# A change to a kernel

A Trainium2 kernel in Tile for eight cores. Each change is traced through the code before it is run; then its result is given, and at the end why.

## The inputs

From the reference program:

~~~python
kernel_name = 'mk_seq_preln_d1_jaxref_r8_90b794'
~~~

The reference program's inputs, by name, type and shape, before any split over the cores:

~~~text
L0_attn_x: bfloat16 [4, 1024, 128]
L0_attn_wq: bfloat16 [128, 128]
L0_attn_w_down: bfloat16 [128, 64]
L0_attn_wk_up: bfloat16 [64, 128]
L0_attn_wv_up: bfloat16 [64, 128]
L0_attn_wo: bfloat16 [128, 128]
L0_ffn_gate_w: bfloat16 [8, 128]
L0_ffn_gate_k: bfloat16 [8, 128, 512]
L0_ffn_up_k: bfloat16 [8, 128, 512]
L0_ffn_down_k: bfloat16 [8, 512, 128]
L0_ffn_sh_gate: bfloat16 [128, 256]
L0_ffn_sh_up: bfloat16 [128, 256]
L0_ffn_sh_down: bfloat16 [256, 128]
~~~

## The kernel

This version passes the check below.

~~~python
import numpy as np
import ml_dtypes
from concourse import mybir, bass
BF = mybir.dt.bfloat16
F32 = mybir.dt.float32
I32 = mybir.dt.int32
ACT = mybir.ActivationFunctionType
ALU = mybir.AluOpType
AX = mybir.AxisListType
B, T, E, H, D = 4, 1024, 128, 16, 8
NE, F, FS = 8, 512, 256
EPS = 1e-5
SCALE = float(1.0 / np.sqrt(D))
def input_shard_spec():
    return {"L0_attn_x": (("core_a", "core_b"), None, None)}
def _rope():
    inv = 1.0 / 10000.0 ** (np.arange(0, D, 2, dtype=np.float32) / D)
    ang = np.outer(np.arange(T, dtype=np.float32), inv)
    e = np.arange(E)
    cos = np.cos(ang)[:, (e % D) // 2].T
    sin = np.sin(ang)[:, (e % D) // 2].T * np.where(e % 2 == 0, -1.0, 1.0)[:, None]
    kt = np.stack([cos, sin], axis=1)
    qt = []
    for s in range(2):
        cols = (8 * np.arange(128)[:, None] + 4 * s + np.arange(4)[None, :]).reshape(-1)
        qt.append(kt[:, :, cols])
    return kt.astype(ml_dtypes.bfloat16), np.stack(qt).astype(ml_dtypes.bfloat16)
def _consts():
    c = np.zeros((128, 320), np.float32)
    c[:, 0:128] = np.eye(128)
    key, q = np.arange(128)[:, None], np.arange(64)[None, :]
    c[:, 128:192] = (key // 32) <= (q // 16)
    c[:, 192:256] = c[:, 128:192]
    for h in range(16):
        c[8 * h:8 * h + 8, 256 + h] = 1.0
    return c.astype(ml_dtypes.bfloat16)
def kernel(tc, ins, outs):
    nc = tc.nc
    x, out = ins["L0_attn_x"], outs[0]
    wq, wd = ins["L0_attn_wq"], ins["L0_attn_w_down"]
    wk, wv, wo = ins["L0_attn_wk_up"], ins["L0_attn_wv_up"], ins["L0_attn_wo"]
    gw, gk, uk, dk = ins["L0_ffn_gate_w"], ins["L0_ffn_gate_k"], ins["L0_ffn_up_k"], ins["L0_ffn_down_k"]
    sg, su, sd = ins["L0_ffn_sh_gate"], ins["L0_ffn_sh_up"], ins["L0_ffn_sh_down"]
    kt_np, qt_np = _rope()
    ropek_d = nc.inline_tensor(kt_np, name="ropek_tab")
    ropeq_d = nc.inline_tensor(qt_np, name="ropeq_tab")
    cst_d = nc.inline_tensor(_consts(), name="cst_tab")
    id32_d = nc.inline_tensor(np.eye(128, dtype=np.float32), name="id32_tab")
    with tc.sbuf_pool(name="w", bufs=1) as W, tc.sbuf_pool(name="wk", bufs=2) as K, \
            tc.psum_pool(name="ps", bufs=1) as PS:
        def ps2(name, dtype=F32, shape=None):
            return PS.tile(shape or [128, 1024], dtype, tag="s", bufs=2, name=name)
        def pst(name, dtype=F32, shape=None):
            return PS.tile(shape or [128, 512], dtype, tag="t", bufs=2, name=name)
        zt = W.tile([128, 512], BF, name="zt")
        nc.gpsimd.memset(zt[:], 0.0)
        epst = W.tile([128, 1], F32, name="epst")
        nc.vector.memset(epst[:], EPS)
        wsq = W.tile([128, 1], F32, name="wsq")
        nc.scalar.activation(wsq[:], epst[:], ACT.Sqrt, bias=epst[:])
        xt = W.tile([128, 2, 4, E], BF, name="xt")
        xr = x[0].rearrange("(hh p i) e -> hh p (i e)", i=4, hh=2)
        nc.sync.dma_start(out=xt[:, 0].rearrange("p i e -> p (i e)"), in_=xr[0])
        cst = W.tile([128, 320], BF, name="cst")
        nc.sync.dma_start(out=cst[:], in_=cst_d[:])
        wd_s = W.tile([E, 64], BF, name="wd_s")
        nc.scalar.dma_start(out=wd_s[:], in_=wd[:])
        wkv_s = W.tile([64, 2, E], BF, name="wkv_s")
        nc.scalar.dma_start(out=wkv_s[:, 0], in_=wk[:])
        nc.scalar.dma_start(out=wkv_s[:, 1], in_=wv[:])
        wq2 = W.tile([E, 2, E], BF, name="wq2")
        nc.sync.dma_start(out=wq2[:, 0], in_=wq[:])
        s4_pe = nc.tensor.snap((nc.tensor.partition_id() & 1) * 4)
        ropek = W.tile([128, 2, T], BF, name="ropek")
        nc.sync.dma_start(out=ropek[:, :, 0:256], in_=ropek_d[:, :, 0:256])
        nc.sync.dma_start(out=xt[:, 1].rearrange("p i e -> p (i e)"), in_=xr[1])
        pid = nc.sync.partition_id()
        s_sp = nc.sync.snap(pid & 1)
        ropeq = W.tile([128, 2, 512], BF, name="ropeq")
        for hf in range(2):
            nc.sync.dma_start(out=ropeq[:, :, 256 * hf:256 * hf + 256], in_=ropeq_d[:][s_sp][:, :, 256 * hf:256 * hf + 256])
        nc.sync.dma_start(out=ropek[:, :, 256:], in_=ropek_d[:, :, 256:])
        wo_s = W.tile([E, E], BF, name="wo_s")
        nc.sync.dma_start(out=wo_s[:], in_=wo[:])
        id32 = W.tile([128, 128], F32, name="id32")
        nc.sync.dma_start(out=id32[:], in_=id32_d[:])
        gw_s = W.tile([NE, E], BF, name="gw_s")
        nc.sync.dma_start(out=gw_s[:], in_=gw[:])
        xo = W.tile([128, 2, 2 * E], BF, name="xo")
        xov = x[0].rearrange("(hf p s rho j) e -> s rho p hf (j e)", hf=2, p=64, s=2, rho=2)
        for rho in range(2):
            nc.sync.dma_start(out=xo[64 * rho:64 * rho + 64], in_=xov[s_sp, rho])
        sgu_s = W.tile([E, 2, FS], BF, name="sgu_s")
        nc.sync.dma_start(out=sgu_s[:, 0], in_=sg[:])
        nc.sync.dma_start(out=sgu_s[:, 1], in_=su[:])
        sd_s = W.tile([128, 2, E], BF, name="sd_s")
        nc.sync.dma_start(out=sd_s[:], in_=sd[:].rearrange("(p c) d -> p c d", c=2))
        gk_s = W.tile([E, NE, F], BF, name="gk_s")
        uk_s = W.tile([E, NE, F], BF, name="uk_s")
        dk_s = W.tile([128, NE, 4, E], BF, name="dk_s")
        for e0 in range(0, NE, 4):
            nc.sync.dma_start(out=gk_s[:, e0:e0 + 4], in_=gk[e0:e0 + 4].rearrange("n d f -> d n f"))
            nc.sync.dma_start(out=uk_s[:, e0:e0 + 4], in_=uk[e0:e0 + 4].rearrange("n d f -> d n f"))
            nc.sync.dma_start(out=dk_s[:, e0:e0 + 4], in_=dk[e0:e0 + 4].rearrange("n (p c) d -> p n c d", c=4))
        ident = cst[:, 0:128]
        dmask = cst[:, 128:256]
        hm = W.tile([128, H], F32, name="hm")
        nc.gpsimd.tensor_copy(out=hm[:], in_=cst[:, 256:272])
        va = W.tile([128, 8, H, 9], BF, name="va")
        nc.gpsimd.memset(va[:, :, :, 8:9], 1.0)
        for k in range(1):
            warm = ps2("warm")
            for m in range(5):
                nc.tensor.matmul(warm[:, 512 * (m % 2):512 * (m % 2) + 512], lhsT=zt[:, 0:128], rhs=zt[:], start=True, stop=True)
        def newton(eng, r, t1, v):
            eng.tensor_scalar(out=t1.bitcast(I32), in0=v.bitcast(I32), scalar1=1, scalar2=None, op0=ALU.logical_shift_right)
            eng.tensor_scalar(out=r.bitcast(I32), in0=t1.bitcast(I32), scalar1=-1.0, scalar2=float(0x5f3759df), op0=ALU.mult, op1=ALU.add)
            for _ in range(3):
                eng.tensor_tensor(out=t1, in0=r, in1=r, op=ALU.mult)
                eng.scalar_tensor_tensor(out=t1, in0=t1, scalar=-0.5, in1=v, op0=ALU.mult, op1=ALU.mult)
                eng.scalar_tensor_tensor(out=r, in0=t1, scalar=1.5, in1=r, op0=ALU.add, op1=ALU.mult)
        def swap_pairs(eng, dst, src):
            d3 = dst.rearrange("k (n two) -> k n two", two=2)
            s3 = src.rearrange("k (n two) -> k n two", two=2)
            for a in range(2):
                if eng is nc.scalar:
                    eng.copy(out=d3[:, :, a], in_=s3[:, :, 1 - a])
                else:
                    eng.tensor_copy(out=d3[:, :, a], in_=s3[:, :, 1 - a])
        swap_pairs(nc.gpsimd, wq2[:, 1], wq2[:, 0])
        wdT_ps = ps2("wdT_ps", BF, [128, 2048])
        nc.tensor.transpose(wdT_ps[0:64, 0:128], wd_s[:], ident)
        wdT = W.tile([64, E], BF, name="wdT")
        nc.scalar.copy(out=wdT[:], in_=wdT_ps[0:64, 0:128])
        wc_ps = ps2("wc_ps")
        nc.tensor.matmul(wc_ps[:, 0:256], lhsT=wdT[:], rhs=wkv_s[:].rearrange("l a e -> l (a e)"), start=True, stop=True)
        wk2 = W.tile([E, 2, E], BF, name="wk2")
        wvc = W.tile([E, E], BF, name="wvc")
        nc.scalar.copy(out=wk2[:, 0], in_=wc_ps[:, 0:128])
        swap_pairs(nc.scalar, wk2[:, 1], wc_ps[:, 0:128])
        nc.scalar.copy(out=wvc[:], in_=wc_ps[:, 128:256])
        mv = W.tile([128, 2, 4, 2], F32, name="mv")
        rs = W.tile([128, 2, 4], F32, name="rs")
        xn = W.tile([128, 2, 4, E], BF, name="xn")
        xnT = W.tile([E, 128, 8], BF, name="xnT")
        xnf = xnT[:].rearrange("e p i -> e (p i)")
        wex = W.tile([128, 1], F32, name="wex")
        def ln1(hh):
            st = W.tile([128, 4, 6], F32, name=f"st{hh}")
            for i in range(4):
                nc.vector.bn_stats(out=st[:, i], in_=xt[:, hh, i])
            for i in range(4):
                nc.vector.bn_aggr(out=mv[:, hh, i], in_=st[:, i])
            if hh == 0:
                sd = W.tile([128, 4], F32, name="sd")
                nc.scalar.activation(sd[:], mv[:, 0, :, 1], ACT.Sqrt, bias=epst[:])
                nc.scalar.activation(wex[:], sd[:, 0:1], ACT.Exp, scale=-1.0)
                nc.vector.reciprocal(rs[:, 0], sd[:])
            else:
                v1 = W.tile([128, 4], F32, name="v1")
                t1 = W.tile([128, 4], F32, name="t1")
                nc.gpsimd.tensor_scalar_add(v1[:], mv[:, 1, :, 1], EPS)
                newton(nc.vector, rs[:, 1], t1[:], v1[:])
            pt = pst("pt", BF, [128, 1024])
            ptv = pt[:, 0:512].rearrange("e (i p) -> e i p", i=4)
            xh = xnf[:, 512 * hh:512 * hh + 512].rearrange("e (p i) -> e p i", i=4)
            for i in range(4):
                nc.vector.tensor_scalar(out=xn[:, hh, i], in0=xt[:, hh, i], scalar1=mv[:, hh, i, 0:1], scalar2=rs[:, hh, i:i + 1],
                                  op0=ALU.subtract, op1=ALU.mult)
                nc.tensor.transpose(ptv[:, i], xn[:, hh, i], ident)
                if hh == 0 and i == 1:
                    nc.scalar.copy(out=xh[:, :, i - 1:i + 1], in_=ptv[:, i - 1:i + 1].rearrange("e i p -> e p i"))
                if hh == 0 and i == 3:
                    nc.vector.tensor_copy(out=xh[:, :, i - 1:i + 1], in_=ptv[:, i - 1:i + 1].rearrange("e i p -> e p i"))
            if hh == 1:
                nc.vector.tensor_copy(out=xh[:], in_=ptv[:].rearrange("e i p -> e p i"))
        qm = W.tile([128, 2, H, 256], BF, name="qm")
        qT = W.tile([128, 512], BF, name="qT")
        kT = W.tile([128, T], BF, name="kT")
        def proj_q(hf, ps):
            q_ps = ps("q_ps")
            for a in range(2):
                nc.tensor.matmul(q_ps[:, 256 * a:256 * a + 256], lhsT=wq2[:, a],
                                 rhs=xnT[:, 64 * hf:64 * hf + 64, bass.ds(s4_pe, 4)], start=True, stop=True)
            tmp = K.tile([128, 2, 256], BF, name="rtmp")
            nc.vector.tensor_tensor(out=tmp[:], in0=q_ps[:, 0:512].rearrange("e (a n) -> e a n", a=2),
                                    in1=ropeq[:, :, 256 * hf:256 * hf + 256], op=ALU.mult)
            nc.vector.tensor_tensor(out=qT[:, 256 * hf:256 * hf + 256], in0=tmp[:, 0], in1=tmp[:, 1], op=ALU.add)
        def mask_q(hf, h, eng):
            dst, src, sc = qm[:, hf, h], qT[:, 256 * hf:256 * hf + 256], hm[:, h:h + 1]
            if eng is nc.scalar:
                nc.scalar.activation(dst, src, ACT.Copy, scale=sc)
            else:
                eng.tensor_scalar_mul(dst, src, sc)
        def proj_k(lo, n, ps):
            sl = slice(lo, lo + n)
            k_ps = ps("k_ps")
            for a in range(2):
                nc.tensor.matmul(k_ps[:, n * a:n * a + n], lhsT=wk2[:, a], rhs=xnf[:, sl], start=True, stop=True)
            tmp = K.tile([128, 2, n], BF, name=f"rtmp{n}")
            nc.vector.tensor_tensor(out=tmp[:], in0=k_ps[:, 0:2 * n].rearrange("e (a n) -> e a n", a=2),
                                    in1=ropek[:, :, sl], op=ALU.mult)
            nc.vector.tensor_tensor(out=kT[:, sl], in0=tmp[:, 0], in1=tmp[:, 1], op=ALU.add)
        def proj_v(c, ps):
            v_ps = ps("v_ps")
            for t in (2 * c, 2 * c + 1):
                nc.tensor.matmul(v_ps[:, 128 * (t % 2):128 * (t % 2) + 128], lhsT=xnf[:, 128 * t:128 * t + 128], rhs=wvc[:],
                                 start=True, stop=True)
            nc.vector.tensor_copy(out=va[:, 2 * c:2 * c + 2, :, 0:8],
                                  in_=v_ps[:, 0:256].rearrange("k (t h d) -> k t h d", t=2, d=8))
        def emit_tile(hf, o_ps, pieces):
            s_ps = ps2("s_ps")
            off = 0
            locs = []
            for (pair, t) in pieces:
                q0 = max(0, 64 * t - 256 * hf)
                n = 256 - q0
                for b in range(2):
                    nc.tensor.matmul(s_ps[:, 512 * b + off:512 * b + off + n], lhsT=kT[:, 128 * t:128 * t + 128],
                                     rhs=qm[:, hf, 2 * pair + b, q0:256], start=True, stop=True)
                locs.append((pair, t, off, q0, n))
                off += n
            p_sb = K.tile([128, 2, 512], BF, name="p_sb", bufs=6)
            nc.scalar.activation(p_sb[:, :, 0:off], s_ps[:].rearrange("k (b n) -> k b n", b=2)[:, :, 0:off], ACT.Exp, scale=SCALE)
            dst = [(o, n) for (pair, t, o, q0, n) in locs if t >= 4 * hf]
            if dst:
                if len(dst) == 4:
                    pd = p_sb[:].rearrange("k b (c n) -> k b c n", n=256)[:, :, :, 0:128]
                    md = dmask
                else:
                    step = dst[1][0] - dst[0][0]
                    assert all(o == step * k for k, (o, n) in enumerate(dst))
                    pd = p_sb[:].rearrange("k b (c n) -> k b c n", n=step)[:, :, 0:len(dst), 0:64]
                    md = dmask[:, 0:64]
                sh = [128, 2, pd.shape[2], pd.shape[3]]
                nc.vector.tensor_tensor(out=pd, in0=pd, in1=md.unsqueeze(1).unsqueeze(1).to_broadcast(sh), op=ALU.mult)
            todo = []
            for (pair, t, o, q0, n) in locs:
                for b in range(2):
                    for m in range(2):
                        c0 = 128 * m - q0
                        if c0 <= -128:
                            continue
                        lo = max(c0, 0)
                        todo.append((lo - c0, m, 2 * pair + b, b, o + lo, t))
            todo.sort(key=lambda z: -z[0])
            for (p0, m, h, b, lo, t) in todo:
                nc.tensor.matmul(o_ps[p0:128, 144 * m + 9 * h:144 * m + 9 * h + 9], lhsT=p_sb[:, b, lo:lo + 128 - p0],
                                 rhs=va[:, t, h], start=False, stop=False, skip_group_check=True)
        def o_tile(name):
            o_ps = PS.tile([128, 512], F32, tag="o", bufs=1, name=name)
            nc.tensor.matmul(o_ps[:, 0:288], lhsT=zt[:, 0:128], rhs=zt[:, 0:288], start=True, stop=False, skip_group_check=True)
            return o_ps
        gT = W.tile([E, NE], F32, name="gT")
        def transition(hf, o_ps, y_ps):
            ov = o_ps[:, 0:288].rearrange("p (m h n) -> p m h n", m=2, n=9)
            rden = W.tile([128, 2, H], F32, name=f"rden{hf}")
            an = W.tile([128, 2, H, D], BF, name=f"an{hf}")
            aT_ps = pst("aT_ps", BF, [128, 1024])
            for m in range(2):
                nc.vector.reciprocal(rden[:, m], ov[:, m, :, 8])
            for m in range(2):
                nc.vector.tensor_tensor(out=an[:, m], in0=ov[:, m, :, 0:8], in1=rden[:, m].unsqueeze(2).to_broadcast([128, H, D]), op=ALU.mult)
                nc.tensor.transpose(aT_ps[:, 128 * m:128 * m + 128], an[:, m].rearrange("p h d -> p (h d)"), ident)
            aT = W.tile([E, 2, 2, 64], BF, name=f"aT{hf}")
            nc.vector.tensor_copy(out=aT[:], in_=aT_ps[:, 0:256].rearrange("e (p rho j) -> e j rho p", rho=2, j=2))
            nc.tensor.matmul(y_ps[:, 0:256], lhsT=ident, rhs=xo[:, hf], start=True, stop=False, skip_group_check=True)
            for j in range(2):
                nc.tensor.matmul(y_ps[:, 128 * j:128 * j + 128], lhsT=aT[:, j].rearrange("e rho p -> e (rho p)"), rhs=wo_s[:],
                                 start=False, stop=False, skip_group_check=True)
            st2 = W.tile([128, 2, 6], F32, name=f"st2{hf}")
            mv2 = W.tile([128, 2, 2], F32, name=f"mv2{hf}")
            for j in range(2):
                nc.vector.bn_stats(out=st2[:, j], in_=y_ps[:, 128 * j:128 * j + 128])
            for j in range(2):
                nc.vector.bn_aggr(out=mv2[:, j], in_=st2[:, j])
            v = W.tile([128, 2], F32, name=f"v{hf}")
            r = W.tile([128, 2], F32, name=f"r{hf}")
            t1 = W.tile([128, 2], F32, name=f"t1{hf}")
            nc.vector.tensor_scalar_add(v[:], mv2[:, :, 1], EPS)
            newton(nc.vector, r[:], t1[:], v[:])
            xn2 = W.tile([128, 2, E], F32, name=f"xn2{hf}")
            x2_ps = pst("x2_ps")
            for j in range(2):
                nc.vector.tensor_scalar(out=xn2[:, j], in0=y_ps[:, 128 * j:128 * j + 128], scalar1=mv2[:, j, 0:1], scalar2=r[:, j:j + 1],
                                        op0=ALU.subtract, op1=ALU.mult)
                nc.tensor.transpose(x2_ps[:, 128 * j:128 * j + 128], xn2[:, j], id32[:])
            x2f = W.tile([E, 256], F32, name=f"x2f{hf}")
            x2b = W.tile([E, 256], BF, name=f"x2b{hf}")
            nc.vector.tensor_copy(out=x2f[:], in_=x2_ps[:, 0:256])
            nc.vector.tensor_copy(out=x2b[:], in_=x2_ps[:, 0:256])
            lg_ps = pst("lg_ps")
            for j in range(2):
                nc.tensor.matmul(lg_ps[:, NE * j:NE * j + NE], lhsT=x2f[:, 128 * j:128 * j + 128], rhs=gT[:], start=True, stop=True)
            lg = W.tile([128, 2, NE], F32, name=f"lg{hf}")
            nc.vector.tensor_copy(out=lg[:], in_=lg_ps[:, 0:16].rearrange("p (j n) -> p j n", j=2))
            top = W.tile([128, 2, 8], F32, name=f"top{hf}")
            for j in range(2):
                nc.vector.max(out=top[:, j], in_=lg[:, j])
            z = W.tile([128, 2, NE], F32, name=f"z{hf}")
            th = W.tile([128, 2, NE], F32, name=f"th{hf}")
            ex = W.tile([128, 2, NE], F32, name=f"ex{hf}")
            nc.vector.tensor_tensor(out=z[:], in0=top[:, :, 0:1].to_broadcast([128, 2, NE]), in1=lg[:], op=ALU.subtract)
            nc.scalar.activation(th[:], z[:], ACT.Tanh, scale=0.5)
            nc.vector.tensor_scalar_add(z[:], th[:], 1.0)
            nc.vector.reciprocal(z[:], z[:])
            nc.vector.scalar_tensor_tensor(out=ex[:], in0=th[:], scalar=1.0, in1=z[:], op0=ALU.subtract, op1=ALU.mult)
            den = W.tile([128, 2], F32, name=f"den{hf}")
            nc.vector.reduce_sum(out=den[:], in_=ex[:], axis=AX.X)
            nc.vector.reciprocal(den[:], den[:])
            msk = W.tile([128, 2, NE], F32, name=f"msk{hf}")
            nc.vector.tensor_tensor(out=msk[:], in0=lg[:], in1=top[:, :, 1:2].to_broadcast([128, 2, NE]), op=ALU.is_ge)
            nc.vector.tensor_tensor(out=msk[:], in0=msk[:], in1=ex[:], op=ALU.mult)
            cw = W.tile([128, 2, NE], BF, name=f"cw{hf}")
            nc.vector.tensor_tensor(out=cw[:], in0=msk[:], in1=den[:].unsqueeze(2).to_broadcast([128, 2, NE]), op=ALU.mult)
            xc = W.tile([E, NE, 256], BF, name=f"xc{hf}")
            xnb = W.tile([128, 2, E], BF, name=f"xnb{hf}")
            nc.gpsimd.tensor_copy(out=xnb[:], in_=xn2[:])
            dg = W.tile([128, 2, NE, 128], BF, name=f"dg{hf}")
            for g in range(2):
                for j in range(2):
                    nc.gpsimd.tensor_tensor(out=dg[:, j, 4 * g:4 * g + 4], in0=ident.unsqueeze(1).to_broadcast([128, 4, 128]),
                                            in1=cw[:, j, 4 * g:4 * g + 4].unsqueeze(2).to_broadcast([128, 4, 128]), op=ALU.mult)
                for n2 in range(2):
                    xc_ps = pst("xc_ps")
                    for n1 in range(2):
                        for j in range(2):
                            n = 4 * g + 2 * n2 + n1
                            nc.tensor.matmul(xc_ps[:, 256 * n1 + 128 * j:256 * n1 + 128 * j + 128], lhsT=xnb[:, j], rhs=dg[:, j, n],
                                             start=True, stop=True)
                    n = 4 * g + 2 * n2
                    if hf == 0:
                        nc.vector.tensor_copy(out=xc[:, n:n + 2].rearrange("e n t -> e (n t)"), in_=xc_ps[:])
                    else:
                        nc.scalar.copy(out=xc[:, n:n + 2].rearrange("e n t -> e (n t)"), in_=xc_ps[:])
            return x2b, xc
        nblk = [0]
        def ffn_block(y_ps, gws, uws, dws, x2, ux):
            nblk[0] += 1
            if nblk[0] % 3 == 0:
                g_ps = pst("g_ps")[:]
                u_ps = pst("u_ps")[:]
            else:
                gu = ps2("gu")
                g_ps, u_ps = gu[:, 0:512], gu[:, 512:1024]
            for c in range(2):
                nc.tensor.matmul(g_ps[:, 256 * c:256 * c + 256], lhsT=gws[c], rhs=x2, start=True, stop=True)
            for c in range(2):
                nc.tensor.matmul(u_ps[:, 256 * c:256 * c + 256], lhsT=uws[c], rhs=ux, start=True, stop=True)
            sl = K.tile([128, 512], BF, name="sl", bufs=3)
            nc.scalar.activation(sl[:], g_ps, ACT.Silu)
            a = K.tile([128, 512], BF, name="a", bufs=4)
            nc.vector.tensor_tensor(out=a[:], in0=u_ps, in1=sl[:], op=ALU.mult)
            for c in range(2):
                for j in range(2):
                    nc.tensor.matmul(y_ps[:, 128 * j:128 * j + 128], lhsT=a[:, 256 * c + 128 * j:256 * c + 128 * j + 128], rhs=dws[c],
                                     start=False, stop=False, skip_group_check=True)
        sgv = sgu_s[:].rearrange("d g (p c) -> d g c p", c=2)
        gkv = gk_s[:].rearrange("d n (p c) -> d n c p", c=4)
        ukv = uk_s[:].rearrange("d n (p c) -> d n c p", c=4)
        def ffn(y_ps, x2b, xc):
            ffn_block(y_ps, [sgv[:, 0, c] for c in range(2)], [sgv[:, 1, c] for c in range(2)], [sd_s[:, c] for c in range(2)], x2b[:], x2b[:])
            for n in range(NE):
                for cp in range(2):
                    cs = (2 * cp, 2 * cp + 1)
                    ffn_block(y_ps, [gkv[:, n, c] for c in cs], [ukv[:, n, c] for c in cs], [dk_s[:, n, c] for c in cs], x2b[:], xc[:, n])
        ovw = out[:].rearrange("b (hf p s rho j) e -> hf rho s p b (j e)", hf=2, p=64, s=2, rho=2)
        def send(hf, y_ps):
            mine = W.tile([128, 256], BF, name=f"mine{hf}")
            every = W.tile([128, 8, 256], BF, name=f"every{hf}")
            nc.vector.tensor_copy(out=mine[:], in_=y_ps[:, 0:256])
            with tc.collective(replica_groups=[list(range(8))], shared_outs=[every[:]], sems=1) as cc:
                (recv,) = cc.sems
                cc.remote_dma_broadcast_einops(every[:], mine[:], remote_sem=recv, repeat="R p f -> S p R f")
                cc.wait_inc(recv, 16, acquire=[every[:]])
            ev = every[:].rearrange("p (b s) f -> p s b f", s=2)
            for rho in range(2):
                for s in range(2):
                    eng = nc.sync if s == 0 else (nc.scalar if hf == 1 else nc.sync)
                    eng.dma_start(out=ovw[hf, rho, s], in_=ev[64 * rho:64 * rho + 64, s])
        def masks(hf, lo, hi, eng=nc.vector):
            for h in range(lo, hi):
                mask_q(hf, h, eng)
        ln1(0)
        proj_k(0, 128, ps2)
        proj_q(0, ps2)
        masks(0, 0, 2)
        masks(0, 2, 4, nc.scalar)
        proj_v(0, pst)
        oB = o_tile("oB")
        emit_tile(0, oB, [(0, 0), (1, 0)])
        masks(0, 4, 8)
        emit_tile(0, oB, [(2, 0), (3, 0)])
        proj_k(128, 256, pst)
        proj_v(1, pst)
        for g in range(2):
            masks(0, 8 + 4 * g, 12 + 4 * g)
            for k in range(2):
                emit_tile(0, oB, [(4 * g + 2 * k, 2), (4 * g + 2 * k + 1, 2), (4 + 2 * g + k, 0)])
        proj_k(384, 128, pst)
        ln1(1)
        proj_q(1, pst)
        for g in range(4):
            emit_tile(0, oB, [(2 * g, 3), (2 * g, 1), (2 * g + 1, 3), (2 * g + 1, 1)])
        masks(1, 0, 4)
        masks(1, 4, 16, nc.gpsimd)
        gT_ps = pst("gT_ps", BF, [128, 1024])
        nc.tensor.transpose(gT_ps[:, 0:NE], gw_s[:], ident[0:NE, 0:NE])
        nc.vector.tensor_copy(out=gT[:], in_=gT_ps[:, 0:NE])
        yB = PS.tile([128, 512], F32, tag="y", bufs=1, name="yB")
        x2B, xcB = transition(0, oB, yB)
        oA = o_tile("oA")
        for pair in range(8):
            emit_tile(1, oA, [(pair, 0), (pair, 1)])
            if pair in (1, 2):
                proj_k(256 * (pair + 1), 256, pst)
                proj_v(pair + 1, pst)
        for pair in range(8):
            emit_tile(1, oA, [(pair, 2), (pair, 3)])
        for g in range(2):
            emit_tile(1, oA, [(2 * g, 4), (2 * g + 1, 4)])
        for g in range(4):
            emit_tile(1, oA, [(2 * g, 6), (2 * g + 1, 6), (4 + g, 4)])
        for g in range(4):
            emit_tile(1, oA, [(2 * g, 7), (2 * g, 5), (2 * g + 1, 7), (2 * g + 1, 5)])
        yA = PS.tile([128, 512], F32, tag="o", bufs=1, name="yA")
        x2A, xcA = transition(1, oA, yA)
        ffn(yB, x2B, xcB)
        send(0, yB)
        ffn(yA, x2A, xcA)
        send(1, yA)
~~~

## The check

Each version is built for the chip and then run in the instruction-level simulator with its race detector on. The run must end, and the outputs must be finite and agree with the reference within bounds. A version can fail by a data race, a semaphore race, a deadlock, NaN or inf, wrong values, a read of memory that it has not written, or a refusal by the build. The simulator fills memory that was never written with NaN and refuses most reads of bytes that still belong to an earlier tile. Tile gives a tile its slot at its first write; tiles of one tag take their slots in the order in which the code first writes them, while other ready work may be reordered; a deadlock over slots is found when the kernel is built.

## Change 1, to the kernel above

~~~diff
--- before.py
+++ after.py
@@ -1,5 +1,6 @@
 import numpy as np
 import ml_dtypes
+from contextlib import ExitStack
 from concourse import mybir, bass
 BF = mybir.dt.bfloat16
 F32 = mybir.dt.float32
@@ -47,17 +48,21 @@
     cst_d = nc.inline_tensor(_consts(), name="cst_tab")
     id32_d = nc.inline_tensor(np.eye(128, dtype=np.float32), name="id32_tab")
     with tc.sbuf_pool(name="w", bufs=1) as W, tc.sbuf_pool(name="wk", bufs=2) as K, \
-            tc.psum_pool(name="ps", bufs=1) as PS:
+            tc.psum_pool(name="ps", bufs=1) as PS, ExitStack() as stack:
+        PA = stack.enter_context(tc.psum_pool(name="pa", bufs=1))
         def ps2(name, dtype=F32, shape=None):
-            return PS.tile(shape or [128, 1024], dtype, tag="s", bufs=2, name=name)
+            return PA.tile(shape or [128, 1024], dtype, tag="s", bufs=2, name=name)
+        def psp(name, dtype=F32, shape=None):
+            return PA.tile(shape or [128, 512], dtype, tag="p", bufs=1, name=name)
         def pst(name, dtype=F32, shape=None):
-            return PS.tile(shape or [128, 512], dtype, tag="t", bufs=2, name=name)
+            return PS.tile(shape or [128, 512], dtype, tag="t", bufs=1, name=name)
         zt = W.tile([128, 512], BF, name="zt")
         nc.gpsimd.memset(zt[:], 0.0)
         epst = W.tile([128, 1], F32, name="epst")
         nc.vector.memset(epst[:], EPS)
         wsq = W.tile([128, 1], F32, name="wsq")
         nc.scalar.activation(wsq[:], epst[:], ACT.Sqrt, bias=epst[:])
+        s4_pe = nc.tensor.snap((nc.tensor.partition_id() & 1) * 4)
         xt = W.tile([128, 2, 4, E], BF, name="xt")
         xr = x[0].rearrange("(hh p i) e -> hh p (i e)", i=4, hh=2)
         nc.sync.dma_start(out=xt[:, 0].rearrange("p i e -> p (i e)"), in_=xr[0])
@@ -70,7 +75,6 @@
         nc.scalar.dma_start(out=wkv_s[:, 1], in_=wv[:])
         wq2 = W.tile([E, 2, E], BF, name="wq2")
         nc.sync.dma_start(out=wq2[:, 0], in_=wq[:])
-        s4_pe = nc.tensor.snap((nc.tensor.partition_id() & 1) * 4)
         ropek = W.tile([128, 2, T], BF, name="ropek")
         nc.sync.dma_start(out=ropek[:, :, 0:256], in_=ropek_d[:, :, 0:256])
         nc.sync.dma_start(out=xt[:, 1].rearrange("p i e -> p (i e)"), in_=xr[1])
@@ -110,7 +114,7 @@
         nc.gpsimd.memset(va[:, :, :, 8:9], 1.0)
         for k in range(1):
             warm = ps2("warm")
-            for m in range(5):
+            for m in range(3):
                 nc.tensor.matmul(warm[:, 512 * (m % 2):512 * (m % 2) + 512], lhsT=zt[:, 0:128], rhs=zt[:], start=True, stop=True)
         def newton(eng, r, t1, v):
             eng.tensor_scalar(out=t1.bitcast(I32), in0=v.bitcast(I32), scalar1=1, scalar2=None, op0=ALU.logical_shift_right)
@@ -127,53 +131,40 @@
                     eng.copy(out=d3[:, :, a], in_=s3[:, :, 1 - a])
                 else:
                     eng.tensor_copy(out=d3[:, :, a], in_=s3[:, :, 1 - a])
-        swap_pairs(nc.gpsimd, wq2[:, 1], wq2[:, 0])
-        wdT_ps = ps2("wdT_ps", BF, [128, 2048])
-        nc.tensor.transpose(wdT_ps[0:64, 0:128], wd_s[:], ident)
-        wdT = W.tile([64, E], BF, name="wdT")
-        nc.scalar.copy(out=wdT[:], in_=wdT_ps[0:64, 0:128])
-        wc_ps = ps2("wc_ps")
-        nc.tensor.matmul(wc_ps[:, 0:256], lhsT=wdT[:], rhs=wkv_s[:].rearrange("l a e -> l (a e)"), start=True, stop=True)
-        wk2 = W.tile([E, 2, E], BF, name="wk2")
-        wvc = W.tile([E, E], BF, name="wvc")
-        nc.scalar.copy(out=wk2[:, 0], in_=wc_ps[:, 0:128])
-        swap_pairs(nc.scalar, wk2[:, 1], wc_ps[:, 0:128])
-        nc.scalar.copy(out=wvc[:], in_=wc_ps[:, 128:256])
         mv = W.tile([128, 2, 4, 2], F32, name="mv")
         rs = W.tile([128, 2, 4], F32, name="rs")
         xn = W.tile([128, 2, 4, E], BF, name="xn")
         xnT = W.tile([E, 128, 8], BF, name="xnT")
         xnf = xnT[:].rearrange("e p i -> e (p i)")
         wex = W.tile([128, 1], F32, name="wex")
-        def ln1(hh):
+        def ln1_stats(hh):
             st = W.tile([128, 4, 6], F32, name=f"st{hh}")
             for i in range(4):
                 nc.vector.bn_stats(out=st[:, i], in_=xt[:, hh, i])
             for i in range(4):
                 nc.vector.bn_aggr(out=mv[:, hh, i], in_=st[:, i])
-            if hh == 0:
-                sd = W.tile([128, 4], F32, name="sd")
-                nc.scalar.activation(sd[:], mv[:, 0, :, 1], ACT.Sqrt, bias=epst[:])
-                nc.scalar.activation(wex[:], sd[:, 0:1], ACT.Exp, scale=-1.0)
-                nc.vector.reciprocal(rs[:, 0], sd[:])
-            else:
-                v1 = W.tile([128, 4], F32, name="v1")
-                t1 = W.tile([128, 4], F32, name="t1")
-                nc.gpsimd.tensor_scalar_add(v1[:], mv[:, 1, :, 1], EPS)
-                newton(nc.vector, rs[:, 1], t1[:], v1[:])
-            pt = pst("pt", BF, [128, 1024])
-            ptv = pt[:, 0:512].rearrange("e (i p) -> e i p", i=4)
+        def ln1_norm(hh, rsc, ps, evac):
             xh = xnf[:, 512 * hh:512 * hh + 512].rearrange("e (p i) -> e p i", i=4)
+            pts = []
             for i in range(4):
-                nc.vector.tensor_scalar(out=xn[:, hh, i], in0=xt[:, hh, i], scalar1=mv[:, hh, i, 0:1], scalar2=rs[:, hh, i:i + 1],
-                                  op0=ALU.subtract, op1=ALU.mult)
-                nc.tensor.transpose(ptv[:, i], xn[:, hh, i], ident)
-                if hh == 0 and i == 1:
-                    nc.scalar.copy(out=xh[:, :, i - 1:i + 1], in_=ptv[:, i - 1:i + 1].rearrange("e i p -> e p i"))
-                if hh == 0 and i == 3:
-                    nc.vector.tensor_copy(out=xh[:, :, i - 1:i + 1], in_=ptv[:, i - 1:i + 1].rearrange("e i p -> e p i"))
-            if hh == 1:
-                nc.vector.tensor_copy(out=xh[:], in_=ptv[:].rearrange("e i p -> e p i"))
+                nc.vector.tensor_scalar(out=xn[:, hh, i], in0=xt[:, hh, i], scalar1=mv[:, hh, i, 0:1], scalar2=rsc[:, i:i + 1],
+                                        op0=ALU.subtract, op1=ALU.mult)
+            for g in range(2):
+                pt = ps("pt", BF, [128, 1024])
+                ptv = pt[:, 0:256].rearrange("e (i p) -> e i p", i=2)
+                for i in range(2):
+                    nc.tensor.transpose(ptv[:, i], xn[:, hh, 2 * g + i], ident)
+                if evac[g] is nc.scalar:
+                    nc.scalar.copy(out=xh[:, :, 2 * g:2 * g + 2], in_=ptv.rearrange("e i p -> e p i"))
+                else:
+                    nc.vector.tensor_copy(out=xh[:, :, 2 * g:2 * g + 2], in_=ptv.rearrange("e i p -> e p i"))
+        def ln1_second():
+            ln1_stats(1)
+            v1 = W.tile([128, 4], F32, name="v1")
+            t1 = W.tile([128, 4], F32, name="t1")
+            nc.vector.tensor_scalar_add(v1[:], mv[:, 1, :, 1], EPS)
+            newton(nc.vector, rs[:, 1], t1[:], v1[:])
+            ln1_norm(1, rs[:, 1], psp, (nc.vector, nc.vector))
         qm = W.tile([128, 2, H, 256], BF, name="qm")
         qT = W.tile([128, 512], BF, name="qT")
         kT = W.tile([128, T], BF, name="kT")
@@ -334,36 +325,26 @@
                     else:
                         nc.scalar.copy(out=xc[:, n:n + 2].rearrange("e n t -> e (n t)"), in_=xc_ps[:])
             return x2b, xc
-        nblk = [0]
         def ffn_block(y_ps, gws, uws, dws, x2, ux):
-            nblk[0] += 1
-            if nblk[0] % 3 == 0:
-                g_ps = pst("g_ps")[:]
-                u_ps = pst("u_ps")[:]
-            else:
-                gu = ps2("gu")
-                g_ps, u_ps = gu[:, 0:512], gu[:, 512:1024]
-            for c in range(2):
-                nc.tensor.matmul(g_ps[:, 256 * c:256 * c + 256], lhsT=gws[c], rhs=x2, start=True, stop=True)
-            for c in range(2):
-                nc.tensor.matmul(u_ps[:, 256 * c:256 * c + 256], lhsT=uws[c], rhs=ux, start=True, stop=True)
-            sl = K.tile([128, 512], BF, name="sl", bufs=3)
-            nc.scalar.activation(sl[:], g_ps, ACT.Silu)
-            a = K.tile([128, 512], BF, name="a", bufs=4)
-            nc.vector.tensor_tensor(out=a[:], in0=u_ps, in1=sl[:], op=ALU.mult)
-            for c in range(2):
-                for j in range(2):
-                    nc.tensor.matmul(y_ps[:, 128 * j:128 * j + 128], lhsT=a[:, 256 * c + 128 * j:256 * c + 128 * j + 128], rhs=dws[c],
-                                     start=False, stop=False, skip_group_check=True)
+            gu = PF.tile([128, 512], F32, tag="f", bufs=5, name="gu")
+            nc.tensor.matmul(gu[:, 0:256], lhsT=gws, rhs=x2, start=True, stop=True)
+            nc.tensor.matmul(gu[:, 256:512], lhsT=uws, rhs=ux, start=True, stop=True)
+            sl = K.tile([128, 256], BF, name="sl", bufs=4)
+            nc.scalar.activation(sl[:], gu[:, 0:256], ACT.Silu)
+            a = K.tile([128, 256], BF, name="a", bufs=6)
+            nc.vector.tensor_tensor(out=a[:], in0=gu[:, 256:512], in1=sl[:], op=ALU.mult)
+            for j in range(2):
+                nc.tensor.matmul(y_ps[:, 128 * j:128 * j + 128], lhsT=a[:, 128 * j:128 * j + 128], rhs=dws,
+                                 start=False, stop=False, skip_group_check=True)
         sgv = sgu_s[:].rearrange("d g (p c) -> d g c p", c=2)
         gkv = gk_s[:].rearrange("d n (p c) -> d n c p", c=4)
         ukv = uk_s[:].rearrange("d n (p c) -> d n c p", c=4)
         def ffn(y_ps, x2b, xc):
-            ffn_block(y_ps, [sgv[:, 0, c] for c in range(2)], [sgv[:, 1, c] for c in range(2)], [sd_s[:, c] for c in range(2)], x2b[:], x2b[:])
+            for c in range(2):
+                ffn_block(y_ps, sgv[:, 0, c], sgv[:, 1, c], sd_s[:, c], x2b[:], x2b[:])
             for n in range(NE):
-                for cp in range(2):
-                    cs = (2 * cp, 2 * cp + 1)
-                    ffn_block(y_ps, [gkv[:, n, c] for c in cs], [ukv[:, n, c] for c in cs], [dk_s[:, n, c] for c in cs], x2b[:], xc[:, n])
+                for c in range(4):
+                    ffn_block(y_ps, gkv[:, n, c], ukv[:, n, c], dk_s[:, n, c], x2b[:], xc[:, n])
         ovw = out[:].rearrange("b (hf p s rho j) e -> hf rho s p b (j e)", hf=2, p=64, s=2, rho=2)
         def send(hf, y_ps):
             mine = W.tile([128, 256], BF, name=f"mine{hf}")
@@ -381,29 +362,52 @@
         def masks(hf, lo, hi, eng=nc.vector):
             for h in range(lo, hi):
                 mask_q(hf, h, eng)
-        ln1(0)
-        proj_k(0, 128, ps2)
-        proj_q(0, ps2)
-        masks(0, 0, 2)
-        masks(0, 2, 4, nc.scalar)
-        proj_v(0, pst)
-        oB = o_tile("oB")
+        oB = PS.tile([128, 512], F32, tag="o", bufs=1, name="oB")
+        with tc.manual_schedule(engines={mybir.EngineType.PE, mybir.EngineType.DVE, mybir.EngineType.Activation}):
+            ln1_stats(0)
+            wdT_ps = ps2("wdT_ps", BF, [128, 2048])
+            nc.tensor.transpose(wdT_ps[0:64, 0:128], wd_s[:], ident)
+            wdT = W.tile([64, E], BF, name="wdT")
+            nc.scalar.copy(out=wdT[:], in_=wdT_ps[0:64, 0:128])
+            wc_ps = ps2("wc_ps")
+            nc.tensor.matmul(wc_ps[:, 0:256], lhsT=wdT[:], rhs=wkv_s[:].rearrange("l a e -> l (a e)"), start=True, stop=True)
+            nc.tensor.matmul(oB[:, 0:288], lhsT=zt[:, 0:128], rhs=zt[:, 0:288], start=True, stop=False, skip_group_check=True)
+            sd = W.tile([128, 4], F32, name="sd")
+            nc.scalar.activation(sd[:], mv[:, 0, :, 1], ACT.Sqrt, bias=epst[:])
+            nc.vector.reciprocal(rs[:, 0], sd[:])
+            wk2 = W.tile([E, 2, E], BF, name="wk2")
+            wvc = W.tile([E, E], BF, name="wvc")
+            nc.scalar.copy(out=wk2[:, 0], in_=wc_ps[:, 0:128])
+            swap_pairs(nc.scalar, wk2[:, 1], wc_ps[:, 0:128])
+            nc.scalar.copy(out=wvc[:], in_=wc_ps[:, 128:256])
+            ln1_norm(0, rs[:, 0], ps2, (nc.scalar, nc.vector))
+            nc.scalar.activation(wex[:], sd[:, 0:1], ACT.Exp, scale=-1.0)
+            proj_k(0, 128, ps2)
+            proj_q(0, ps2)
+            masks(0, 0, 2)
+            masks(0, 2, 4, nc.scalar)
+        proj_v(0, psp)
+        masks(0, 10, 12, nc.gpsimd)
+        masks(0, 14, 16, nc.gpsimd)
         emit_tile(0, oB, [(0, 0), (1, 0)])
         masks(0, 4, 8)
         emit_tile(0, oB, [(2, 0), (3, 0)])
-        proj_k(128, 256, pst)
-        proj_v(1, pst)
+        proj_k(128, 256, psp)
+        proj_v(1, psp)
         for g in range(2):
-            masks(0, 8 + 4 * g, 12 + 4 * g)
+            masks(0, 8 + 4 * g, 10 + 4 * g)
             for k in range(2):
                 emit_tile(0, oB, [(4 * g + 2 * k, 2), (4 * g + 2 * k + 1, 2), (4 + 2 * g + k, 0)])
-        proj_k(384, 128, pst)
-        ln1(1)
-        proj_q(1, pst)
+            if g == 0:
+                ln1_second()
+                proj_k(384, 128, psp)
+        proj_q(1, psp)
+        for p in (3, 5, 7):
+            masks(1, 2 * p, 2 * p + 2, nc.gpsimd)
         for g in range(4):
             emit_tile(0, oB, [(2 * g, 3), (2 * g, 1), (2 * g + 1, 3), (2 * g + 1, 1)])
-        masks(1, 0, 4)
-        masks(1, 4, 16, nc.gpsimd)
+        for p in (0, 1, 2, 4, 6):
+            masks(1, 2 * p, 2 * p + 2)
         gT_ps = pst("gT_ps", BF, [128, 1024])
         nc.tensor.transpose(gT_ps[:, 0:NE], gw_s[:], ident[0:NE, 0:NE])
         nc.vector.tensor_copy(out=gT[:], in_=gT_ps[:, 0:NE])
@@ -413,8 +417,8 @@
         for pair in range(8):
             emit_tile(1, oA, [(pair, 0), (pair, 1)])
             if pair in (1, 2):
-                proj_k(256 * (pair + 1), 256, pst)
-                proj_v(pair + 1, pst)
+                proj_k(256 * (pair + 1), 256, psp)
+                proj_v(pair + 1, psp)
         for pair in range(8):
             emit_tile(1, oA, [(pair, 2), (pair, 3)])
         for g in range(2):
@@ -423,6 +427,8 @@
             emit_tile(1, oA, [(2 * g, 6), (2 * g + 1, 6), (4 + g, 4)])
         for g in range(4):
             emit_tile(1, oA, [(2 * g, 7), (2 * g, 5), (2 * g + 1, 7), (2 * g + 1, 5)])
+        stack.close()
+        PF = stack.enter_context(tc.psum_pool(name="pf", bufs=1, reuse_waits="tile"))
         yA = PS.tile([128, 512], F32, tag="o", bufs=1, name="yA")
         x2A, xcA = transition(1, oA, yA)
         ffn(yB, x2B, xcB)
~~~

### Trace

1. The hunks in order.
   - Pools: `PA` holds tag "s" (2 slots) and the new tag "p" (1 slot). `PS` keeps "t" (now `bufs=1`), "o" and "y".
   - `s4_pe` is computed earlier on PE.
   - The warm loop goes from 5 matmuls to 3.
   - The block from `swap_pairs(nc.gpsimd, wq2[:, 1], wq2[:, 0])` to the `wvc` copy is deleted.
   - `ln1` splits into `ln1_stats`, `ln1_norm` and `ln1_second`.
   - `ffn_block` uses one bank from `PF`, tag "f", five slots; `sl` and `a` shrink to 256 columns; `ffn` loops over single chunks.
   - The main sequence opens with a `manual_schedule` block that takes back the `wdT`/`wc_ps`/`wk2`/`wvc` lines. Masks are redistributed.
   - Later `proj_k`/`proj_v` calls take `psp`. `stack.close()` precedes `PF`.

2. PSUM banks. Before the close: "s" is [128,1024] F32, 4 KiB, two banks, times 2 gives 4; "p" 1; "t" 1; "o" 1; "y" 1. The total is 8, and the Trainium skill's PSUM page gives 8 banks of 2 KiB. After the close `PA` returns 5 banks, and `PF` takes 5 tiles of 512 F32, one bank each. The total is again 8, so it fits.

3. Single-slot "t". In `transition`, `aT_ps` is last read by the copy into `aT`, before `x2_ps` is first written. `x2_ps` is last read by `x2b`, before `lg_ps`; `lg_ps` is read into `lg`, before the first `xc_ps`. Each `xc_ps` is copied out before the next. Does any instruction need two "t" tiles live together? `ffn_block` no longer takes "t". No cycle here.

4. Single-slot "p". Each `k_ps` or `q_ps` is released by the multiply into `tmp`, each `v_ps` by the copy into `va`, and each `pt` in `ln1_second` by its evacuation. The users are sequential. Closed.

5. Tag "s" inside the manual block, two slots. `warm` (before the block), `wdT_ps`, `wc_ps`, `pt` (g=0), `pt` (g=1), `k_ps`, `q_ps`. The first `pt` takes the `wdT_ps` slot, released by the `wdT` copy. The second takes the `wc_ps` slot, released by `nc.scalar.copy(out=wvc[:], in_=wc_ps[:, 128:256])`, which the code places on Activation before the `pt` evacuation. Could written engine order block? PE transposes for g=1 wait only for Activation copies, which wait on the `wc_ps` matmul already earlier on PE. The Sqrt waits for `mv` from DVE statistics, which wait only for the `xt` DMA. DVE's `reciprocal` waits for the Sqrt, whose only Activation predecessor in the block is the `wdT` copy. No cycle appears.

6. `ln1_norm` indices. For hh=0, g=0: `xn[:, 0, 0]` and `xn[:, 0, 1]` go to `ptv[:, 0]`, `ptv[:, 1]`, then to `xh[:, :, 0:2]`. g=1 covers i=2,3 into `xh[:, :, 2:4]`. For hh=1 the same fills columns 512 to 1023. `rsc[:, i:i + 1]` on `rs[:, 0]` is [128,1]. The transposes write 128-column unit-step bf16 runs, so pairs are aligned words. All written.

7. Reads of `xnf`. `proj_k(0, 128)`, `proj_k(128, 256)` and `proj_k(384, 128)` stay below 512. `proj_q(0, ps2)` reads p=0..63, i.e. columns 0..511. `proj_q(1, psp)` follows `ln1_second()`, which runs at g=0. Each is covered.

8. Masks. hf=0: 0-1, 2-3, 10-11, 14-15, 4-7, 8-9, 12-13: sixteen heads. hf=1: p=3,5,7 on GpSimd and p=0,1,2,4,6 on DVE: sixteen heads. In g=0 the tiles use pairs 0..3 at t=2 (heads 0..7) and pairs 4, 5 at t=0 (heads 8..11): heads 8-9 come from DVE and 10-11 from GpSimd, all before in the code. GpSimd operands are `qT`, `qm` and `hm`, all SBUF. Closed.

9. The `ffn_block` chunks. `gu[:, 0:256]` and `gu[:, 256:512]` share one bank, both `start=True`. The second clears bits, not data, and neither half accumulates, so the first half stands. `dws` is `sd_s[:, c]` or `dk_s[:, n, c]`, matching the chunk c of the gate and up views. Shared 2 chunks plus 8 × 4 gives 34 calls, the same work as before.

10. The deleted block, line by line against the new block. `wdT_ps`, `wdT`, `wc_ps`, `wk2`, `swap_pairs(nc.scalar, wk2[:, 1], ...)` and `wvc` return. Does `swap_pairs(nc.gpsimd, wq2[:, 1], wq2[:, 0])` return? The manual block holds only one `swap_pairs` call, the `wk2` one, and neither `ln1_*` nor the later sequence calls it.

11. Writers of `wq2`: `wq2 = W.tile([E, 2, E], BF, name="wq2")` is followed by `nc.sync.dma_start(out=wq2[:, 0], in_=wq[:])`. That fills 128 of 256 columns per partition. No other printed line writes `wq2[:, 1]`.

12. Readers: `proj_q` is unchanged and loops `for a in range(2)` with `lhsT=wq2[:, a]`. At a=0 the operand is the DMA data. At a=1 it is `wq2[:, 1]`, 128×128 bf16 that nothing wrote. The first such matmul is in `proj_q(0, ps2)` and writes `q_ps[:, 256:512]`. Could an earlier tile have left finite bytes there? `W` is `bufs=1` and `wq2` has its own name, so its slot is fresh.

13. Consequence. The unwritten half holds NaN in the simulator. If the read is let through, `q_ps[:, 256:512]` is NaN, `tmp[:, 1]` is NaN and `qT` is NaN, then every score. The read itself comes first, on every schedule, since no instruction exists that could write these bytes in time.

14. Remaining place: `stack.close()` and `reuse_waits="tile"`. `PA` was entered after `PS` and closes first, so nesting holds; how that option builds its waits is not shown. `PF` is bound before the first `ffn_block` call.

15. Ranking. The certain fault is the never-written `wq2[:, 1]` read by the a=1 matmul of `proj_q(0, ps2)`. NaN on the way is the same fault seen one step later. Slot and bank counts close. The forecast is a failure by a read of memory never written, with NaN as the alternative form of report.

Verdict before the run: it reads memory that it has not written, or goes out of bounds (chance of passing: 2 in 100).

### Result

The version read memory that it had not written, or went out of bounds.

~~~text
concourse.bass_interp.WorkerFailure: Worker process crashed during simulation: 1 (exit code 1), 2 (exit code 1), 3 (exit code 1), 4 (exit code 1), 5 (exit code 1), 6 (exit code 1), 7 (exit code 1), 8 (exit code 1)
Worker 1 raised RuntimeError: Attempt to read data for sbuf tensor wq2_123 (id: 13) accessed memory that's uninitialized
(The other workers' errors are in this exception's `raised`, and on stderr.)
~~~

## Trying a fix

Steps 10 to 12 found this fault: the uninitialized sbuf tensor, likely `wq2` behind the message's `wq2_123` (id: 13), lacks its `wq2[:, 1]` half. All eight workers crashed, since every core runs `proj_q`. The deleted GpSimd `swap_pairs` must return before its first reader.

~~~diff
--- before.py
+++ after.py
@@ -132,4 +132,5 @@
                 else:
                     eng.tensor_copy(out=d3[:, :, a], in_=s3[:, :, 1 - a])
+        swap_pairs(nc.gpsimd, wq2[:, 1], wq2[:, 0])
         mv = W.tile([128, 2, 4, 2], F32, name="mv")
         rs = W.tile([128, 2, 4], F32, name="rs")
~~~

The two copies fill the even and odd columns of `wq2[:, 1]` from the half that the DMA loads, before the manual block reads it. GpSimd is outside that block's engine list, and its copies wait only for the DMA, so no cycle arises. No tile is added and PSUM stays at 8 banks. The remaining risk is a fault behind the first, chiefly the reuse of `PA`'s banks by `PF` under `reuse_waits="tile"`. Chance of passing: 88 in 100.

The patched version passed the check.

The run confirms that restoring the GpSimd swap suffices in the simulator; the patched version was not run on a chip. The patch cures the fault and gives up no part of the change. The call could also stand elsewhere before `proj_q(0, ps2)`. "its copies wait only for the DMA" holds for their operands alone: in the code the copy into `hm` comes before them on GpSimd and waits for the `cst` DMA, so they may also wait behind it. No cycle follows.

## Why change 1 failed

The deciding rule, that a matmul's SBUF read must follow a write of those bytes, is the simulator's, as the check states. Before the change, the set-up call wrote both interleaved halves of the pair-swapped weights, and Tile ordered the a=1 matmul after it.

On a chip (not run) the code itself shows harm: leftover SBUF bytes would enter `qT` through `tmp[:, 1]` and spoil the scores.

The trace in hindsight. The forecast before the run of change 1 was right, and steps 10 to 12 decided it.

Step 5 is false in "PE transposes for g=1 wait only for Activation copies" as the whole of PE's waits: those transposes also wait for the DVE writes of `xn`, which need `rs` from `reciprocal` and so the Sqrt. No cycle follows, since the Sqrt waits for the statistics of `xt` and, through Activation's order, for the `wdT` copy, whose transpose is already earlier on PE.

Step 14 left `reuse_waits="tile"` open, its code not being printed; the patched version passes with it. The passing result also settles the bank, slot and ordering doubts of steps 2 to 5 for the simulator. Step 13's NaN alternative did not occur: the read was refused first.

To carry over. When a set-up block is deleted and re-entered elsewhere, match every removed call to its new place, and for each tile half still read (here `wq2[:, 1]`) find a remaining writer.
